# A change to a kernel

A Trainium2 kernel in raw Bass. Each change is traced through the code before it is run; then its result is given, and at the end why.

## The inputs

From the reference program:

~~~python
kernel_name = 'mk_seq_postln_d1_jaxref_r4_7253f3'
~~~

The reference program's inputs, by name, type and shape:

~~~text
L0_attn_x: float32 [8, 1024, 256]
L0_attn_Wq: float32 [256, 256]
L0_attn_bq: float32 [256]
L0_attn_Wk: float32 [256, 256]
L0_attn_bk: float32 [256]
L0_attn_Wv: float32 [256, 256]
L0_attn_bv: float32 [256]
L0_attn_Wo: float32 [256, 256]
L0_attn_bo: float32 [256]
L0_attn_ln_g: float32 [256]
L0_attn_ln_b: float32 [256]
L0_ffn_ln1_g: float32 [256]
L0_ffn_ln1_b: float32 [256]
L0_ffn_w1: float32 [1024, 256]
L0_ffn_b1: float32 [1024]
L0_ffn_ln2_g: float32 [1024]
L0_ffn_ln2_b: float32 [1024]
L0_ffn_w2: float32 [256, 1024]
L0_ffn_b2: float32 [256]
~~~

## The kernel

This version passes the check below. Parts that the changes do not touch are left out, as marked.

~~~python
from contextlib import ExitStack
import numpy as np
import concourse.bass as bass
from concourse import mybir
F32 = mybir.dt.float32
F32R = mybir.dt.float32r
ALU = mybir.AluOpType
ACT = mybir.ActivationFunctionType
AX_X = mybir.AxisListType.X
P = 128
EPS = 1e-5
ROUNDER = 1.5 * 2.0 ** 23
# ... lines 13 to 18 left out
NVEC = _at
SEEDED = (0, 1)
ATTEND_AT = (2, 3, 2, 0, 3, 2, 0, 3)
ROW = {"bq": 0, "bv": 1, "bo": 2, "b2": 3}
def wait_for(eng, semaphore, count):
    if not isinstance(count, int) or count > 0:
        eng.wait_ge(semaphore, count)
def both_halves(nc, x_tok, x_chan, wq, wk, wv, wo, w1, w2, vecs_d, rows_d, ident_d, mask_d, x1_scratch, out):
    NB, _, T, C = x_tok.shape
    N = T * P
    CH = C // P
    D = 16
    HEADS = C // D
    PAIRS = T // 2
# ... lines 33 to 38 stand in the diff
    TB = 4
    TOK = TB * P
    NK = NB * T // TB
# ... lines 42 to 51 left out
    with ExitStack() as ctx:
        def sb(name, shape, dt=F32):
            return ctx.enter_context(nc.sbuf_tensor(name, shape, dt))
        def sem(name):
            return ctx.enter_context(nc.semaphore(name))
        ring = ctx.enter_context(nc.psum_tensor("ring", [P, 4, 512], F32))
        ff_yps = ctx.enter_context(nc.psum_tensor("qps_sps_aps_then_y", [P, TB, 512], F32))
        qps, sps, aps = ff_yps[:, 0], ff_yps[:, 1], ff_yps[:, 2:4]
        vecs = sb("vecs", [P, NVEC])
        rows = sb("rows", [P, len(ROW), C])
# ... lines 62 to 67 left out
        xt = sb("xt", [P, 2, T, C])
# ... lines 69 to 72 left out
        w_hi, w_lo = sb("w_hi", [P, 2, CH, C], F32R), sb("w_lo", [P, 2, CH, C], F32R)
        wv_full, wo_full = sb("wv_full", [P, CH, C]), sb("wo_full", [P, CH, C])
# ... lines 75 to 79 left out
        bq_parts = sb("bq_parts", [P, 2, C], F32R)
        mask = sb("mask", [P, P])
        part = sb("part", [P, P], F32R)
        u_row = sb("u_row", [P, C])
        c_row = sb("c_row", [P, C])
# ... lines 85 to 109 left out
        eps = sb("eps", [P, T])
        rsZ = sb("rsZ", [P, T])
        nmr = sb("nmr", [P, T])
# ... lines 113 to 118 stand in the diff
                                                ("ff_flat", "ff_g_safe", "ff_g_all", "ff_g_inv", "ff_rho", "ff_sig"))
        ff_gain1 = sb("ff_gain1", [P, CH])
        ff_rs1 = sb("ff_rs1", [P, TB])
# ... lines 122 to 132 left out
        def dying(name, shape, dt=F32):
            return early.enter_context(nc.sbuf_tensor(name, shape, dt))
        w_raw = dying("w_raw", [P, 4, CH, C])
        xc = dying("xc", [P, CH, N])
        more = dying("more", [P, XB * TB * (C + 1) - 2 * CH * N])
        xc_hi, xc_lo, qw = [None] * 2, [None] * 2, [None] * 2
        xc_hi[0] = dying("xc_hi0", [P, CH, N], F32R)
        xc_lo[0] = dying("xc_lo0", [P, CH, N], F32R)
# ... lines 141 to 143 left out
        xc_hi[1] = dying("xc_hi1", [P, CH, N], F32R)
        xc_lo[1] = dying("xc_lo1", [P, CH, N], F32R)
        ek = dying("ek", [P, CH, N])
# ... lines 147 to 159 left out
        ff_yc = sb("ff_yc_over_xt_lo", [P, TB, C])
        ff_accp, ff_accd = sb("ff_accp_over_xt_lo", [P, TOK]), sb("ff_accd_over_xt_lo", [P, TOK])
        xt_in = [sem(f"xt_in{n}") for n in range(2)]
# ... lines 163 to 169 stand in the diff
        w_scaled = sem("w_scaled")
        w_high = [sem(f"w_high{n}") for n in range(4)]
        w_ready = [sem(f"w_ready{n}") for n in range(4)]
        bq_hi_ok, bq_ready = sem("bq_hi_ok"), sem("bq_ready")
# ... lines 174 to 178 left out
        rows_mm = sem("rows_mm")
        rows_ok = sem("rows_ok")
        xc_hi_ok, xc_lo_ok = sem("xc_hi_ok"), sem("xc_lo_ok")
        xt_hi_ok, xt_lo_ok, xt_c_ok = sem("xt_hi_ok"), sem("xt_lo_ok"), sem("xt_c_ok")
        k_mm, k_max, k_maxb, k_bias, k_exp = (sem(s) for s in ("k_mm", "k_max", "k_maxb", "k_bias", "k_exp"))
# ... lines 184 to 219 left out
        def q_bank(v):
            return aps[:, 1] if v % 2 == 0 else qps
# ... lines 222 to 227 left out
        f_raw = w_raw[:].rearrange("p n a c -> p (n a c)")
# ... lines 229 to 233 left out
        def ff_bank(k, m):
            return ring[:, (USES * k + FIRST_AT[m]) % RING]
        def ff_ht_bank(k, c):
            return ring[:, (USES * k + HT_AT[c]) % RING]
        def ff_sum_bank(k):
            return ring[:, (USES * k + SUM_AT) % RING]
# ... lines 240 to 258 stand in the diff
                    return
                wait_for(sp, z_ok, T * (b - 1))
                sp.dma_start(xt[:, b % 2], x_tok[b]).then_inc(xt_in[b % 2], 16)
            def store(b):
                if not 0 <= b < NB:
                    return
                for g in range(NG):
                    sp.wait_ge(x1_ok, T * b + GROUP * (g + 1))
                    sp.dma_start(x1_scratch[b, :, g * GROUP:(g + 1) * GROUP], z[:, g * GROUP:(g + 1) * GROUP]
                                 ).then_inc(x1_out, 16)
            def ff_load(k):
                sp.dma_start(ff_x1[:, k % XB], x1_scratch[k // 2, :, (k % 2) * TB:(k % 2 + 1) * TB]
                             ).then_inc(ff_x1_in[k % XB], 16)
            def ff_load_over(k):
                sp.wait_ge(ff_n_ok, TB * (k - XB + 1))
                sp.wait_ge(ff_x1c_ok, PIECES * (k - XB + 1))
                ff_load(k)
            def ff_store(k):
# ... lines 277 to 289 stand in the diff
                    sp.dma_start(f_raw, w2.rearrange("p a f -> p (a f)")).then_inc(f_in, 16)
                tok_load(b + 1)
                if b == 0:
                    sp.wait_ge(rows_mm, 1)
# ... lines 294 to 300 stand in the diff
            ff_load_over(XB)
            store(NB - 1)
            sp.wait_ge(x1_out, 16 * NG * NB)
# ... lines 304 to 309 left out
            for g in range(2):
                sp.wait_ge(l_act, g + 2)
                if g == 1:
                    sp.wait_ge(l_dve, 1)
                sp.dma_start(out[NB - 1, :, T - TB + 2 * g:T - TB + 2 * g + 2], ff_z[:, (NK - 1) % 2, 2 * g:2 * g + 2]
                             ).then_inc(ff_o_out[(NK - 1) % 2], 16)
            sp.wait_ge(ff_o_out[0], 8 * NK)
            sp.wait_ge(ff_o_out[1], 8 * NK + 16)
        @block.gpsimd
        def _(pool):
            nc.gpsimd.memset(nhalf[:], -0.5).then_inc(half_ok, 1)
            for n, value in enumerate((ROUNDER + 1.0, 2.0, -1.0)):
                nc.gpsimd.memset(tern_bias[:, n:n + 1], value).then_inc(half_ok, 1)
            def chan_lo(b, c):
                if not 1 <= b < NB:
# ... lines 325 to 333 stand in the diff
                ts = slice(g * GROUP, (g + 1) * GROUP)
                pool.wait_ge(xt_hi_ok, b + 1)
                wait_for(pool, xe_mm, b)
                nc.gpsimd.tensor_tensor(xt_lo[:, ts], xt[:, b % 2, ts], xt_hi[:, ts].bitcast(F32), ALU.subtract
                                        ).then_inc(xt_lo_ok, 1)
                pool.wait_ge(xt_lo_ok, NG * b + g + 1)
            def tok_c(b, g):
                if not 0 <= b < NB:
                    return
                ts = slice(g * GROUP, (g + 1) * GROUP)
                pool.wait_ge(xt_lo_ok, NG * b + g + 1)
                if b == 0:
                    pool.wait_ge(rows_ok, 2)
                nc.gpsimd.tensor_tensor(xt[:, b % 2, ts], xt[:, b % 2, ts],
                                        c_row[:].rearrange("p (o c) -> p o c", o=1).to_broadcast([P, GROUP, C]),
                                        ALU.add).then_inc(xt_c_ok, 1)
                pool.wait_ge(xt_c_ok, NG * b + g + 1)
            def q_normalise(b, g):
                if not 0 <= b < NB:
                    return
                pool.wait_ge(q_inv, NG * b + g + 1)
                v = qw[b % 2][:, g * GROUP:(g + 1) * GROUP].rearrange("p t (h d) -> p (t h) d", d=D)
                nc.gpsimd.tensor_tensor(
                    v, v, qinv[:, g].rearrange("p (h o) -> p h o", o=1).to_broadcast([P, GROUP * HEADS, D]),
                    ALU.mult).then_inc(q_norm, 1)
                pool.wait_ge(q_norm, NG * b + g + 1)
            def attention_rstd(b, g):
# ... lines 361 to 364 left out
                nc.gpsimd.tensor_tensor(veA[:, gs], mvA[:, gs, 1], eps[:, gs], ALU.add).then_inc(a_eps, 1)
                pool.wait_ge(a_eps, NG * b + g + 1)
                nc.gpsimd.tensor_tensor(rsA[:, gs], veA[:, gs], nhalf[:, gs], ALU.pow).then_inc(a_rstd, 1)
            def norm_rstd(b, g):
# ... lines 369 to 375 left out
                nc.gpsimd.tensor_tensor(veZ[:, gs], vaZ[:, gs], eps[:, gs], ALU.add).then_inc(z_eps, 1)
# ... lines 377 to 391 left out
            def ff_norm_rstd(k):
# ... lines 393 to 396 left out
                nc.gpsimd.tensor_tensor(ff_rs1[:], ff_x1[:, k % XB, :, C], nhalf[:, 0:TB], ALU.pow).then_inc(ff_n_rstd, 1)
            def ff_hidden_rstd(k):
# ... lines 399 to 401 left out
                nc.gpsimd.tensor_tensor(ff_rsH[:], ff_var[:], nhalf[:, 0:TB], ALU.pow).then_inc(ff_r_rstd, 1)
            def ff_out_rstd(k):
# ... lines 404 to 407 left out
                nc.gpsimd.tensor_tensor(ff_rsZ[:], ff_veZ[:], nhalf[:, 0:TB], ALU.pow).then_inc(ff_z_rstd, 1)
            def ff_keep_residual(k, piece):
# ... lines 410 to 418 left out
                nc.gpsimd.tensor_tensor(ff_x1c[:, k % 2, ts], ff_x1[:, k % XB, ts, 0:C],
                                        ff_c_row[:].rearrange("p (o c) -> p o c", o=1).to_broadcast([P, n, C]),
                                        ALU.add).then_inc(ff_x1c_ok, 1)
            def ff_square_sum(k, m):
# ... lines 423 to 429 left out
                a = ff_sq[:, 0] if m == 1 else ff_accp[:]
                nc.gpsimd.tensor_tensor(ff_accp[:], a, ff_sq[:, m], ALU.add).then_inc(ff_sum_p, 1)
# ... lines 432 to 440 stand in the diff
                if b in (2, 5):
                    ternary_round(b // 5, 0)
                q_normalise(b, 1)
                chan_lo(b + 2, 0)
                tok_lo(b, 0)
                tok_lo(b, 1)
                attention_rstd(b - 1, 0)
                tok_c(b, 0)
                chan_lo(b + 2, 1)
                tok_c(b, 1)
# ... lines 451 to 506 left out
            for g in range(2):
                pool.wait_ge(l_eps, g + 1)
                nc.gpsimd.tensor_tensor(l_rs[:, 2 * g:2 * g + 2], l_ve[:, 2 * g:2 * g + 2], nhalf[:, 0:2], ALU.pow
                                        ).then_inc(l_rstd, 1)
        @block.scalar
        def _(act):
# ... lines 513 to 521 stand in the diff
                               ).then_inc(w_high[n], 1)
            def fold_wo():
                act.wait_ge(w_in[3], 16)
                act.wait_ge(v_in, 16)
                for c in range(CH):
                    nc.scalar.activation(lnb_wo[:, c], wo_full[:, c], ACT.Copy, scale=vec("ln_b", c)
                                         ).then_inc(w_scaled, 1)
                act.wait_ge(w_scaled, CH)
                for c in range(CH):
                    nc.scalar.activation(wo_full[:, c], wo_full[:, c], ACT.Copy, scale=vec("ln_g", c)
                                         ).then_inc(w_scaled, 1)
            def tok_hi(b):
                if not 0 <= b < NB:
                    return
                act.wait_ge(xt_in[b % 2], 16 * (b // 2 + 1))
                wait_for(act, xe_mm, b)
                nc.scalar.copy(xt_hi[:], xt[:, b % 2]).then_inc(xt_hi_ok, 1)
            def q_exponent(b, g):
                if not 0 <= b < NB:
                    return
                act.wait_ge(q_sub, PAIRS * b + 2 * (g + 1))
                v = qw[b % 2][:, g * GROUP:(g + 1) * GROUP]
                nc.scalar.activation(v, v, ACT.Exp).then_inc(q_exp, 1)
            def k_exponent(b, c):
# ... lines 546 to 551 stand in the diff
                                     ACT.Exp, bias=kbias[:, c:c + 1], accum_out=esum[:, c:c + 1]
                                     ).then_inc(k_exp, 1)
            def q_bias(b, v):
                if not 1 <= b < NB:
                    return
                act.wait_ge(q_sub, PAIRS * b + v - 1)
                if b == 1 and v == 0:
                    act.wait_ge(bq_in, 16)
                if v == 0:
                    wait_for(act, y_out, T * (b - 2))
                nc.scalar.copy(q_bank(v).rearrange("p (a c) -> p a c", c=C),
                               rows[:, ROW["bq"]].rearrange("p (o c) -> p o c", o=1).to_broadcast([P, 2, C])
                               ).then_inc(q_seed, 1)
            def state_copy(b):
# ... lines 566 to 568 left out
                nc.scalar.copy(xe[:].rearrange("p a c -> p (a c)"), sps).then_inc(xe_ok, 1)
            def product_out(b, t):
# ... lines 571 to 575 left out
                nc.scalar.copy(z[:, t, 0:C], a_bank(b, t)[:, P:P + C]).then_inc(y_out, 1)
            def state_out(b):
# ... lines 578 to 580 left out
                nc.scalar.copy(st[:].rearrange("p a c -> p (a c)"), sps[:, 0:C]).then_inc(st_ok, 1)
            def projected_high(b):
# ... lines 583 to 585 left out
                nc.scalar.copy(r_hi[:], r_f[:]).then_inc(r_hi_ok, 1)
            def pt_high(b, n):
                if not 0 <= b < NB:
                    return
                act.wait_ge(pt_tr, PAIRS * b + n + 1)
                g, c = n // CH, n % CH
                wait_for(act, ap_mm, T * (b - 1) + GROUP * (g + 1))
                nc.scalar.copy(pt_hi[:, c, g * 512:(g + 1) * 512], ring[:, n]).then_inc(pt_hi_ok, 1)
            def et_high(b, n):
                if not 0 <= b < NB:
                    return
                act.wait_ge(et_tr, PAIRS * b + n + 1)
                nc.scalar.copy(et_hi[:, 2 * n:2 * n + 2].rearrange("p t c -> p (t c)"), ring[:, n]
                               ).then_inc(et_hi_ok, 1)
# ... lines 600 to 652 left out
            def ff_square_and_high(k, m):
# ... lines 654 to 657 left out
                if n == 0:
                    act.wait_ge(pt_tr, PAIRS * NB)
                if n == FC // 2:
                    act.wait_ge(et_tr, PAIRS * NB)
# ... lines 662 to 667 left out
                nc.scalar.copy(ff_a_hi[:, m % DEPTH], ff_bank(k, m)).then_inc(ff_hi_ok, 1)
# ... lines 669 to 674 left out
            def ff_normalise_out(k, ts):
                if not 0 <= k < NK:
                    return
                act.wait_ge(ff_z_nmr, k + 1)
# ... lines 679 to 695 stand in the diff
                q_bias(b + 1, 1)
                squares(b - 2, 1)
                state_out(b - 1)
# ... lines 699 to 701 left out
                k_exponent(b, 0)
                chan_hi(b + 2)
                tok_hi(b)
                product_out(b - 1, 0)
                q_exponent(b + 1, 0)
# ... lines 707 to 868 left out
        def _(dve):
            nc.vector.memset(ones[:], 1.0).then_inc(consts, 1)
            nc.vector.memset(part[:].bitcast(F32), 2.0 / P).then_inc(consts, 1)
            def split_lo(out, full, hi):
                return nc.vector.tensor_tensor(out, full, hi.bitcast(F32), ALU.subtract)
            def weight_low(n):
                dve.wait_ge(w_high[n], 1)
                w = w_raw[:, n].rearrange("p a c -> p (a c)")
                hi, lo = (v[:, n].rearrange("p a c -> p (a c)") for v in (w_hi, w_lo))
                split_lo(lo, w, hi).then_inc(w_ready[n], 1)
            def split_vectors():
                dve.wait_ge(v_in, 16)
                nc.vector.tensor_copy(vparts[:, :, 0], vecs[:]).then_inc(v_hi_ok, 1)
                dve.wait_ge(v_hi_ok, 1)
                split_lo(vparts[:, :, 1], vecs[:], vparts[:, :, 0]).then_inc(v_ready, 1)
            def q_maximum(b, v):
                if not 0 <= b < NB:
                    return
                dve.wait_ge(q_mm, PAIRS * b + v + 1)
                nc.vector.tensor_reduce(qmx[:, v % 2], q_bank(v).rearrange("p (h d) -> p h d", d=D), AX_X, ALU.max
                                        ).then_inc(q_max, 1)
            def q_centre(b, v):
                if not 0 <= b < NB:
                    return
                dve.wait_ge(q_max, PAIRS * b + v + 1)
                nc.vector.tensor_tensor(
                    qw[b % 2][:, 2 * v:2 * v + 2].rearrange("p t (h d) -> p (t h) d", d=D),
                    q_bank(v).rearrange("p (h d) -> p h d", d=D),
                    qmx[:, v % 2].rearrange("p (h o) -> p h o", o=1).to_broadcast([P, 2 * HEADS, D]),
                    ALU.subtract).then_inc(q_sub, 1)
            def q_denominator(b, g):
                if not 0 <= b < NB:
                    return
                dve.wait_ge(q_exp, NG * b + g + 1)
                nc.vector.tensor_reduce(qsum[:, g], qw[b % 2][:, g * GROUP:(g + 1) * GROUP].rearrange(
                    "p t (h d) -> p (t h) d", d=D), AX_X, ALU.add).then_inc(q_sum, 1)
            def q_inverse(b, g):
                if not 0 <= b < NB:
                    return
                dve.wait_ge(q_sum, NG * b + g + 1)
                nc.vector.reciprocal(qinv[:, g], qsum[:, g]).then_inc(q_inv, 1)
# ... lines 910 to 936 left out
            def k_maximum(b, c):
                if not 0 <= b < NB:
                    return
                dve.wait_ge(k_mm, CH * b + c + 1)
                nc.vector.tensor_reduce(kmx[:, c:c + 1], ring[:, 2 * c:2 * c + 2].rearrange(
                    "p a n -> p (a n)"), AX_X, ALU.max).then_inc(k_max, 1)
                dve.wait_ge(k_max, CH * b + c + 1)
                nc.vector.tensor_tensor(kbm[:, c:c + 1], kmx[:, c:c + 1], vec("bk", c), ALU.add
                                        ).then_inc(k_maxb, 1)
                dve.wait_ge(k_maxb, CH * b + c + 1)
                nc.vector.tensor_tensor(kbias[:, c:c + 1], vec("bk", c), kbm[:, c:c + 1], ALU.subtract
                                        ).then_inc(k_bias, 1)
# ... lines 949 to 1015 left out
            def pt_low(b, n):
                if not 0 <= b < NB:
                    return
                dve.wait_ge(pt_hi_ok, PAIRS * b + n + 1)
                g, c = n // CH, n % CH
                seg = slice(g * 512, (g + 1) * 512)
                split_lo(pt_lo[:, c, seg], ring[:, n], pt_hi[:, c, seg]).then_inc(pt_lo_ok, 1)
            def et_low(b, n):
                if not 0 <= b < NB:
                    return
                dve.wait_ge(et_hi_ok, PAIRS * b + n + 1)
                split_lo(et_lo[:, 2 * n:2 * n + 2].rearrange("p t c -> p (t c)"), ring[:, n],
                         et_hi[:, 2 * n:2 * n + 2].rearrange("p t c -> p (t c)")).then_inc(et_lo_ok, 1)
            def ff_split_gain():
# ... lines 1030 to 1120 left out
            def ff_residual(k, ts):
                if not 0 <= k < NK:
                    return
                for t in ts:
                    dve.wait_ge(ff_x1c_ok, PIECES * k + t * PIECES // TB + 1)
                    nc.vector.scalar_tensor_tensor(
                        out=ff_z[:, k % 2, t], in0=ff_yc[:, t], scalar=ff_gain[:, t:t + 1], in1=ff_x1c[:, k % 2, t],
                        op0=ALU.mult, op1=ALU.add).then_inc(ff_z_ok, 1)
# ... lines 1129 to 1134 left out
            def ff_out_variance(k):
# ... lines 1136 to 1142 left out
                nc.vector.tensor_scalar(ff_veZ[:], ff_mvZ[:, :, 1], EPS, None, ALU.add).then_inc(ff_z_eps, 1)
            def last_variance(g):
# ... lines 1145 to 1150 left out
                nc.vector.tensor_scalar(l_ve[:, ts], l_mv[:, ts, 1], EPS, None, ALU.add).then_inc(l_eps, 1)
            def last_shift(g):
                ts = slice(2 * g, 2 * g + 2)
# ... lines 1154 to 1156 left out
            def ff_out_shift(k):
                if not 0 <= k < NK:
                    return
                dve.wait_ge(ff_z_rstd, k + 1)
# ... lines 1161 to 1195 stand in the diff
                state(b - 1)
                if b in (2, 5):
                    ternary_scales(b // 5)
                q_inverse(b, 0)
                q_maximum(b + 1, 0)
                k_maximum(b, 0)
                projected(b - 1)
                q_centre(b + 1, 0)
# ... lines 1204 to 1213 stand in the diff
                product_stats(b - 1, 0)
                q_centre(b + 1, 2)
                q_maximum(b + 1, 3)
                q_centre(b + 1, 3)
                product_stats(b - 1, 1)
                product_stats(b - 1, 2)
                q_denominator(b + 1, 0)
                product_stats(b - 1, 3)
                product_stats(b - 1, 4)
                pt_low(b, 0)
                out_variance(b - 1, 0)
                pt_low(b, 1)
                product_stats(b - 1, 5)
                product_stats(b - 1, 6)
                et_low(b, 0)
                et_low(b, 1)
                product_stats(b - 1, 7)
                pt_low(b, 2)
                pt_low(b, 3)
                q_denominator(b + 1, 1)
# ... lines 1234 to 1241 stand in the diff
            state(NB - 2)
            q_inverse(NB - 1, 0)
            k_maximum(NB - 1, 0)
# ... lines 1245 to 1247 left out
            k_maximum(NB - 1, 1)
            ff_sum_columns()
            q_inverse(NB - 1, 1)
# ... lines 1251 to 1373 left out
            nc.vector.tensor_scalar(ff_z[:, (NK - 1) % 2, 3], ff_z[:, (NK - 1) % 2, 3], l_rs[:, 3:4], l_shift[:, 3:4],
                                    ALU.mult, ALU.add).then_inc(l_dve, 1)
# ... lines 1376 to 1382 stand in the diff
                for dst, src in ((sps[:, 0:C], wo_full), (aps[:, 0, 0:C], lnb_wo[:])):
                    for c in range(CH):
                        last = nc.tensor.matmul(dst, ones[:], src[:, c], start=(c == 0), stop=(c == CH - 1))
                last.then_inc(rows_mm, 1)
            def weight_sums(n):
                pe.wait_ge(f_abs, 2 * n + 2)
                pe.wait_ge(y_out, T * (3 * n) + 7)
                for h in range(2):
                    last = nc.tensor.matmul(aps[:, 0, 0:1], ones[:], wabs[:, n, h:h + 1], start=(h == 0), stop=(h == 1))
                last.then_inc(f_sum, 1)
            def ternary_bias():
                pe.wait_ge(v_ready, 1)
                pe.wait_ge(f_tern, 4)
                pe.wait_ge(q_sub, PAIRS * NB)
                j = VEC["ln1_b"][0]
                for m in range(FC):
                    for c in range(CH):
                        last = nc.tensor.matmul(qps[:, 2 * m:2 * m + 2], t1[:, c, m * P:(m + 1) * P],
                                                vparts[:, j + c], start=(m == 0 and c == 0), stop=(c == CH - 1),
                                                skip_group_check=True)
                last.then_inc(f_bias, 1)
            def ternary_rows(first, last):
# ... lines 1405 to 1407 left out
                for n in range(first, last):
                    h, m = n // FC, n % FC
                    for piece in range(2):
                        j = VEC[("ln2_g", "ln2_b")[h]][0] + m
                        mm = nc.tensor.matmul(
                            qps[:, h * C:(h + 1) * C], vparts[:, j, piece:piece + 1].to_broadcast([P, P]),
                            t2[:, m], start=(n == 0 and piece == 0),
# ... lines 1415 to 1442 stand in the diff
            pe.wait_ge(w_ready[1], 1)
# ... lines 1444 to 1450 stand in the diff
                    ms, ns = slice(m * P, (m + 1) * P), slice(h * 512, (h + 1) * 512)
                    for w, a in split3(w_hi[:, 1, c, ms], w_lo[:, 1, c, ms],
                                       xc_hi[b % 2][:, c, ns], xc_lo[b % 2][:, c, ns]):
                        last = nc.tensor.matmul(ring[:, 2 * m + h], w, a, start=(n == 0), stop=(n == 5))
                        n += 1
                if h == 1:
                    last.then_inc(k_mm, 1)
            def state_product(b):
# ... lines 1459 to 1461 left out
                if b == 0:
                    pe.wait_ge(w_in[2], 16)
                for d in range(CH):
                    ds = slice(d * P, (d + 1) * P)
                    for a in range(CH):
                        last = nc.tensor.matmul(sps[:, d * C + d * P:d * C + (d + 1) * P], xe[:, a, ds],
                                                wv_full[:, a, ds], start=(d == 0 and a == 0), stop=(a == CH - 1),
                                                skip_group_check=True)
                last.then_inc(s_mm, 1)
            def state_transpose(b):
# ... lines 1472 to 1474 left out
                for c in range(CH):
                    s0, s1 = s_cols(c)
                    last = nc.tensor.transpose(sps[:, c * P:(c + 1) * P], r_f[:, c, s0:s1], ident[:])
                last.then_inc(st_tr, 1)
            def state_project(b):
# ... lines 1480 to 1482 left out
                for c in range(CH):
                    last = nc.tensor.matmul(sps[:, c * C:(c + 1) * C], st[:, c], wo_full[:, c], start=(c == 0), stop=True,
                                            skip_group_check=True)
                last.then_inc(m_mm, 1)
            def attend(b, t):
# ... lines 1488 to 1490 left out
                if t == 0:
                    pe.wait_ge(r_lo_ok, b + 1)
                    if b == 0:
                        pe.wait_ge(rows_ok, 2)
                    if b in (1, 4):
                        pe.wait_ge(f_mean, b // 4 + 1)
                if t % GROUP == 0:
                    pe.wait_ge(pt_lo_ok, PAIRS * b + CH * (g + 1))
                if t in (1, 3) and b + 2 < NB:
                    pe.wait_ge(q_sub, PAIRS * (b + 2) + (3 if t == 1 else 4))
# ... lines 1501 to 1503 left out
                for c in range(CH):
                    out = a_bank(b, t)[:, c * P:c * P + RW]
                    for k, (l, r) in enumerate(split3(pt_hi[:, c, ts], pt_lo[:, c, ts],
                                                      r_hi[:, c], r_lo[:, c])):
                        last = nc.tensor.matmul(out, l, r, start=(c == 0 and k == 0),
                                                stop=(c == CH - 1 and k == 2), skip_group_check=True)
                last.then_inc(ap_mm, 1)
            def state_sum(b, n):
                if not 0 <= b < NB:
                    return
                pe.wait_ge(et_lo_ok, PAIRS * b + n + 1)
                if n % 2 == 0:
# ... lines 1516 to 1521 stand in the diff
                        for k, (x, e) in enumerate(split3(xt_hi[:, t, as_], xt_lo[:, t, as_],
                                                          et_hi[:, t], et_lo[:, t])):
                            last = nc.tensor.matmul(
                                sps[:, a * C:(a + 1) * C], x, e, start=(t == 0 and a == 0 and k == 0),
                                stop=(t == T - 1 and k == 2), skip_group_check=True)
                if n == PAIRS - 1:
                    last.then_inc(xe_mm, 1)
            def q_transposes(b, n):
                if not 0 <= b < NB:
                    return
                g, c = n // CH, n % CH
                if b == 0 and n == 0:
                    pe.wait_ge(m_in, 32)
                pe.wait_ge(k_exp, CH * b + n // 2 + 1)
                pe.wait_ge(q_norm, NG * b + g + 1)
                for j in range(GROUP):
                    last = nc.tensor.transpose(ring[:, n, j * P:(j + 1) * P],
                                               qw[b % 2][:, g * GROUP + j, c * P:(c + 1) * P], ident[:])
                last.then_inc(pt_tr, 1)
            def e_transposes(b, n):
                if not 0 <= b < NB:
                    return
                pe.wait_ge(pt_lo_ok, PAIRS * b + n + 1)
                pe.wait_ge(k_exp, CH * (b + 1))
                for h in range(2):
                    for c in range(CH):
                        t = 2 * n + h
                        last = nc.tensor.transpose(ring[:, n, h * C + c * P:h * C + (c + 1) * P],
                                                   ek[:, c, t * P:(t + 1) * P], ident[:])
                last.then_inc(et_tr, 1)
# ... lines 1552 to 1554 left out
            def ff_transposes(k, c):
# ... lines 1556 to 1558 left out
                if k == 0 and c == 0:
                    pe.wait_ge(et_lo_ok, PAIRS * (NB - 1) + 1)
                if k == 0 and c == 1:
                    pe.wait_ge(et_lo_ok, PAIRS * (NB - 1) + 3)
                if k == 1 and c == 0:
                    pe.wait_ge(et_lo_ok, PAIRS * (NB - 1) + 4)
# ... lines 1565 to 1570 left out
                for t in range(TB):
                    last = nc.tensor.transpose(ff_ht_bank(k, c)[:, t * P:(t + 1) * P], ff_xn[:, t, c * P:(c + 1) * P],
                                               ident[:])
                last.then_inc(ff_ht_tr, 1)
            def ff_sum_transposes(k):
# ... lines 1576 to 1582 left out
                for t in range(TB):
                    last = nc.tensor.transpose(ff_sum_bank(k)[:, t * P:(t + 1) * P], ff_accd[:, t * P:(t + 1) * P],
                                               ident[:])
                last.then_inc(ff_r_tr, 1)
            def ff_first(k, m):
# ... lines 1588 to 1623 left out
                if k == 0 and m == 0:
                    pe.wait_ge(et_lo_ok, PAIRS * (NB - 1) + 2)
# ... lines 1626 to 1630 left out
            def ff_second(k, m):
# ... lines 1632 to 1638 left out
                for t in range(TB):
                    if m == 0:
                        wait_for(pe, ff_yc_ok, TB * (k - 1) + t + 1)
                    if k == 0 and m == 0:
                        if t == 0:
                            pe.wait_ge(q_sub, PAIRS * NB)
# ... lines 1645 to 1647 left out
                        else:
                            pe.wait_ge(y_out, T * NB - 3 + t)
                    for j, a in enumerate((ff_a_hi, ff_a_lo)):
# ... lines 1651 to 1657 stand in the diff
                state_product(b - 1)
                k_product(b, 0, 1)
                q_product(b + 1, 0)
                state_transpose(b - 1)
                k_product(b, 1, 0)
# ... lines 1663 to 1670 stand in the diff
                q_transposes(b, 1)
                q_product(b + 1, 3)
                attend(b - 1, 1)
# ... lines 1674 to 1677 left out
                q_transposes(b, 2)
                e_transposes(b, 0)
                attend(b - 1, 6)
                e_transposes(b, 1)
# ... lines 1682 to 1776 left out
def program(nc, a, out):
    NB, _, T, C = a["x_tok"].shape
# ... lines 1779 to 1782 left out
def kernel(**inputs):
# ... lines 1784 to 1787 left out
    B, N, C = x.shape
    T = N // P
    x_tok = x.reshape(B, P, T, C)
# ... lines 1791 to 1817 left out
~~~

## The check

Each version is built for the chip and then run in the instruction-level simulator with its race detector on. The run must end, and the outputs must be finite and agree with the reference within bounds. A version can fail by a data race, a semaphore race, a deadlock, NaN or inf, wrong values, a read of memory that it has not written, or a refusal by the build. The simulator fills memory that was never written with NaN and refuses most reads of bytes that still belong to an earlier tile.

## Change 1, to the kernel above

~~~diff
--- before.py
+++ after.py
@@ -33,6 +33,8 @@
     GROUP = 4
     NG = T // GROUP
     HALF = N // 2
+    FIRST = ((0, N // 4), (N // 4, N // 2), (N // 2, N))
+    SPARKS = 20
     F = w1.shape[2]
     FC = F // P
     RW = C + P
@@ -113,6 +115,7 @@
         nhalf = sb("nhalf", [P, T])
         fence = sb("fence", [P, 1])
         tern_bias = sb("tern_bias", [P, 3])
+        spark = sb("spark", [P, 1])
         ff_xn = sb("ff_xn", [P, TB, C])
         ff_g_hi = sb("ff_g_hi", [P, FC], F32R)
         ff_flat, ff_g_safe, ff_g_all, ff_g_inv, ff_rho, ff_sig = (sb(n, [P, FC]) for n in
@@ -163,7 +166,8 @@
         xc_in = sem("xc_in")
         bq_in, rows_in = sem("bq_in"), sem("rows_in")
         first_in = [sem(f"first_in{h}") for h in range(2)]
-        first_hi_ok = sem("first_hi_ok")
+        first_hi_ok, first_lo_ok = sem("first_hi_ok"), sem("first_lo_ok")
+        second_in = sem("second_in")
         w_in = [sem(f"w_in{n}") for n in range(4)]
         v_in, m_in = sem("v_in"), sem("m_in")
         consts, half_ok = sem("consts"), sem("half_ok")
@@ -240,19 +244,22 @@
         block = ctx.enter_context(nc.Block())
         @block.sync
         def _(sp):
-            sp.dma_start(w_raw[:, 0], wq).then_inc(w_in[0], 16)
+            def first_load(h):
+                half = slice(h * HALF, (h + 1) * HALF)
+                sp.dma_start(xc[:, :, half], x_chan[0][:, :, half]).then_inc(first_in[h], 16)
+            first_load(0)
             sp.dma_start(rows[:, 0], rows_d[:, 0]).then_inc(bq_in, 16)
-            for h in range(2):
-                sp.dma_start(xc[:, :, h * HALF:(h + 1) * HALF], x_chan[0][:, :, h * HALF:(h + 1) * HALF]
-                             ).then_inc(first_in[h], 16)
-            sp.dma_start(w_raw[:, 1], wk).then_inc(w_in[1], 16)
-            sp.dma_start(vecs[:], vecs_d).then_inc(v_in, 16)
-            sp.dma_start(wv_full[:], wv).then_inc(w_in[2], 16)
+            first_load(1)
+            sp.dma_start(ek[:], x_chan[1]).then_inc(second_in, 16)
             sp.dma_start(wo_full[:], wo).then_inc(w_in[3], 16)
+            sp.dma_start(xt[:, 0], x_tok[0]).then_inc(xt_in[0], 16)
             def chan_load(b):
-                if not 0 <= b < NB:
-                    return
-                sp.wait_ge(xc_lo_ok, CH * b)
+                if not 2 <= b < NB:
+                    return
+                if b == 2:
+                    sp.wait_ge(first_lo_ok, len(FIRST))
+                else:
+                    sp.wait_ge(xc_lo_ok, CH * (b - 1))
                 sp.dma_start(xc[:], x_chan[b]).then_inc(xc_in, 16)
             def tok_load(b):
                 if not 0 <= b < NB:
@@ -277,13 +284,14 @@
                 dst = out[k // 2, :, (k % 2) * TB:(k % 2 + 1) * TB]
                 sp.wait_ge(ff_o_ok, TB * (k + 1))
                 sp.dma_start(dst, ff_z[:, k % 2]).then_inc(ff_o_out[k % 2], 16)
-            chan_load(1)
-            sp.dma_start(xt[:, 0], x_tok[0]).then_inc(xt_in[0], 16)
+            chan_load(2)
+            sp.dma_start(wv_full[:], wv).then_inc(w_in[2], 16)
             sp.dma_start(ident[:], ident_d).then_inc(m_in, 16)
             sp.dma_start(mask[:], mask_d).then_inc(m_in, 16)
             sp.dma_start(rows[:, 1:], rows_d[:, 1:]).then_inc(rows_in, 16)
             for b in range(NB):
-                chan_load(b + 2)
+                if b >= 1:
+                    chan_load(b + 2)
                 store(b - 2)
                 if b == 4:
                     sp.wait_ge(f_tern, 4)
@@ -294,7 +302,7 @@
                     sp.dma_start(f_raw, w1.rearrange("p a f -> p (a f)")).then_inc(f_in, 16)
             sp.wait_ge(x1_out, 16 * NG * (NB - 2))
             sp.wait_ge(f_tern, 8)
-            sp.wait_ge(xc_lo_ok, CH * NB)
+            sp.wait_ge(xc_lo_ok, CH * (NB - 1))
             for k in range(XB):
                 ff_load(k)
             store(NB - 2)
@@ -325,9 +333,10 @@
                     return
                 pool.wait_ge(xc_hi_ok, b)
                 wait_for(pool, k_mm, CH * (b - 1))
-                nc.gpsimd.tensor_tensor(xc_lo[b % 2][:, c], xc[:, c], xc_hi[b % 2][:, c].bitcast(F32), ALU.subtract
+                raw = ek if b == 1 else xc
+                nc.gpsimd.tensor_tensor(xc_lo[b % 2][:, c], raw[:, c], xc_hi[b % 2][:, c].bitcast(F32), ALU.subtract
                                         ).then_inc(xc_lo_ok, 1)
-                pool.wait_ge(xc_lo_ok, CH * b + c + 1)
+                pool.wait_ge(xc_lo_ok, CH * (b - 1) + c + 1)
             def tok_lo(b, g):
                 if not 0 <= b < NB:
                     return
@@ -432,9 +441,29 @@
             nc.gpsimd.memset(inv_c[:], 1.0 / C).then_inc(half_ok, 1)
             nc.gpsimd.memset(eps[:], EPS).then_inc(half_ok, 1)
             pool.wait_ge(half_ok, 6)
+            pool.wait_ge(bq_in, 16)
+            for h in range(2):
+                nc.gpsimd.tensor_copy(bq_parts[:, h], rows[:, ROW["bq"]]).then_inc(bq_hi_ok, 1)
+            pool.wait_ge(bq_hi_ok, 2)
+            for h in range(2):
+                nc.gpsimd.tensor_tensor(bq_parts[P // 2:, h], rows[P // 2:, ROW["bq"]],
+                                        bq_parts[P // 2:, h].bitcast(F32), ALU.subtract).then_inc(bq_ready, 1)
+                pool.wait_ge(bq_ready, h + 1)
+            pool.wait_ge(w_high[1], 1)
+            nc.gpsimd.tensor_tensor(w_lo[:, 1], w_raw[:, 1], w_hi[:, 1].bitcast(F32), ALU.subtract
+                                    ).then_inc(w_ready[1], 1)
+            pool.wait_ge(w_ready[1], 1)
             chan_lo(1, 0)
             chan_lo(1, 1)
-            for b in range(NB - 1):
+            q_normalise(0, 0)
+            tok_lo(0, 0)
+            q_normalise(0, 1)
+            tok_lo(0, 1)
+            chan_lo(2, 0)
+            chan_lo(2, 1)
+            tok_c(0, 0)
+            tok_c(0, 1)
+            for b in range(1, NB - 1):
                 norm_rstd(b - 2, 0)
                 norm_rstd(b - 2, 1)
                 q_normalise(b, 0)
@@ -513,9 +542,12 @@
             def chan_hi(b):
                 if not 1 <= b < NB:
                     return
-                act.wait_ge(xc_in, 16 * b)
-                wait_for(act, k_mm, CH * (b - 1))
-                nc.scalar.copy(xc_hi[b % 2][:], xc[:]).then_inc(xc_hi_ok, 1)
+                if b == 1:
+                    act.wait_ge(second_in, 16)
+                else:
+                    act.wait_ge(xc_in, 16 * (b - 1))
+                    act.wait_ge(k_mm, CH * (b - 1))
+                nc.scalar.copy(xc_hi[b % 2][:], ek[:] if b == 1 else xc[:]).then_inc(xc_hi_ok, 1)
             def weight_high(n):
                 act.wait_ge(w_in[n], 16)
                 nc.scalar.copy(w_hi[:, n].rearrange("p a c -> p (a c)"), w_raw[:, n].rearrange("p a c -> p (a c)")
@@ -546,6 +578,8 @@
                 if not 0 <= b < NB:
                     return
                 act.wait_ge(k_bias, CH * b + c + 1)
+                if b == 0:
+                    act.wait_ge(xc_lo_ok, c + 1)
                 wait_for(act, et_tr, PAIRS * b)
                 wait_for(act, e_inv, CH * b)
                 nc.scalar.activation(ek[:, c], ring[:, 2 * c:2 * c + 2].rearrange("p a n -> p (a n)"),
@@ -679,17 +713,36 @@
                 for t in ts:
                     nc.scalar.activation(ff_z[:, k % 2, t], ff_z[:, k % 2, t], ACT.Identity, bias=ff_nmr[:, t:t + 1],
                                          scale=ff_rsZ[:, t:t + 1]).then_inc(ff_o_ok, 1)
+            act.dma_start(vecs[:], vecs_d).then_inc(v_in, 16)
+            act.dma_start(w_raw[:, 0], wq).then_inc(w_in[0], 16)
+            act.dma_start(w_raw[:, 1], wk).then_inc(w_in[1], 16)
             act.wait_ge(half_ok, 6)
-            for h in range(2):
-                half = slice(h * HALF, (h + 1) * HALF)
-                act.wait_ge(first_in[h], 16)
-                nc.scalar.copy(xc_hi[0][:, :, half], xc[:, :, half]).then_inc(first_hi_ok, 1)
+            nc.scalar.activation(spark[:], nhalf[:, 0:1], ACT.Exp)
+            for n, (t0, t1_) in enumerate(FIRST):
+                act.wait_ge(first_in[n // 2], 16)
+                nc.scalar.copy(xc_hi[0][:, :, t0:t1_], xc[:, :, t0:t1_]).then_inc(first_hi_ok, 1)
             weight_high(1)
-            fold_wo()
             chan_hi(1)
             q_exponent(0, 0)
+            fold_wo()
+            q_bias(1, 0)
             q_exponent(0, 1)
-            for b in range(NB - 1):
+            q_bias(1, 1)
+            tok_hi(0)
+            k_exponent(0, 0)
+            chan_hi(2)
+            k_exponent(0, 1)
+            pt_high(0, 0)
+            pt_high(0, 1)
+            q_exponent(1, 0)
+            et_high(0, 0)
+            et_high(0, 1)
+            pt_high(0, 2)
+            pt_high(0, 3)
+            et_high(0, 2)
+            et_high(0, 3)
+            q_exponent(1, 1)
+            for b in range(1, NB - 1):
                 q_bias(b + 1, 0)
                 state_copy(b - 1)
                 squares(b - 2, 0)
@@ -1161,35 +1214,50 @@
                 wait_for(dve, ff_o_ok, TB * k)
                 nc.vector.scalar_tensor_tensor(out=ff_nmr[:], in0=ff_mvZ[:, :, 0], scalar=-1.0, in1=ff_rsZ[:],
                                                op0=ALU.mult, op1=ALU.mult).then_inc(ff_z_nmr, 1)
+            def folded_rows_out():
+                dve.wait_ge(rows_mm, 1)
+                nc.vector.tensor_copy(u_row[:], sps[:, 0:C]).then_inc(rows_ok, 1)
+                nc.vector.tensor_tensor(c_row[:], aps[:, 0, 0:C], rows[:, ROW["bo"]], ALU.add).then_inc(rows_ok, 1)
+            split_vectors()
+            ff_split_gain()
             dve.wait_ge(w_in[0], 16)
             nc.vector.tensor_copy(w_hi[:, 0].rearrange("p a c -> p (a c)"), w_raw[:, 0].rearrange("p a c -> p (a c)")
                                   ).then_inc(w_high[0], 1)
             weight_low(0)
-            dve.wait_ge(bq_in, 16)
-            for h in range(2):
-                nc.vector.tensor_copy(bq_parts[:, h], rows[:, ROW["bq"]]).then_inc(bq_hi_ok, 1)
-            dve.wait_ge(bq_hi_ok, 2)
-            for h in range(2):
-                split_lo(bq_parts[P // 2:, h], rows[P // 2:, ROW["bq"]], bq_parts[P // 2:, h]).then_inc(bq_ready, 1)
-            for h in range(2):
-                half = slice(h * HALF, (h + 1) * HALF)
-                dve.wait_ge(first_hi_ok, h + 1)
-                split_lo(xc_lo[0][:, :, half], xc[:, :, half], xc_hi[0][:, :, half]).then_inc(xc_lo_ok, 1)
-            weight_low(1)
-            for v in range(2):
+            for n, (t0, t1_) in enumerate(FIRST):
+                dve.wait_ge(first_hi_ok, n + 1)
+                split_lo(xc_lo[0][:, :, t0:t1_], xc[:, :, t0:t1_], xc_hi[0][:, :, t0:t1_]
+                         ).then_inc(first_lo_ok, 1)
+            for v in range(PAIRS):
                 q_maximum(0, v)
                 q_centre(0, v)
-            split_vectors()
-            q_maximum(0, 2)
-            q_centre(0, 2)
             q_denominator(0, 0)
-            q_maximum(0, 3)
-            q_centre(0, 3)
-            def folded_rows_out():
-                dve.wait_ge(rows_mm, 1)
-                nc.vector.tensor_copy(u_row[:], sps[:, 0:C]).then_inc(rows_ok, 1)
-                nc.vector.tensor_tensor(c_row[:], aps[:, 0, 0:C], rows[:, ROW["bo"]], ALU.add).then_inc(rows_ok, 1)
-            for b in range(NB - 1):
+            q_inverse(0, 0)
+            k_maximum(0, 0)
+            q_denominator(0, 1)
+            q_inverse(0, 1)
+            k_maximum(0, 1)
+            q_maximum(1, 0)
+            q_centre(1, 0)
+            q_maximum(1, 1)
+            pt_low(0, 0)
+            pt_low(0, 1)
+            dve.wait_ge(rows_in, 16)
+            folded_rows_out()
+            q_centre(1, 1)
+            et_low(0, 0)
+            et_low(0, 1)
+            pt_low(0, 2)
+            pt_low(0, 3)
+            q_maximum(1, 2)
+            q_centre(1, 2)
+            et_low(0, 2)
+            et_low(0, 3)
+            q_maximum(1, 3)
+            q_centre(1, 3)
+            q_denominator(1, 0)
+            q_denominator(1, 1)
+            for b in range(1, NB - 1):
                 residual(b - 2, 0)
                 residual(b - 2, 1)
                 e_inverse(b - 1)
@@ -1204,10 +1272,6 @@
                 q_maximum(b + 1, 1)
                 projected_low(b - 1)
                 k_maximum(b, 1)
-                if b == 0:
-                    q_denominator(0, 1)
-                    dve.wait_ge(rows_in, 16)
-                    folded_rows_out()
                 q_inverse(b, 1)
                 q_centre(b + 1, 1)
                 q_maximum(b + 1, 2)
@@ -1234,8 +1298,6 @@
                 et_low(b, 2)
                 et_low(b, 3)
                 out_variance(b - 1, 1)
-                if b == 0:
-                    ff_split_gain()
             residual(NB - 3, 0)
             residual(NB - 3, 1)
             e_inverse(NB - 2)
@@ -1376,7 +1438,8 @@
         @block.tensor
         def _(pe):
             pe.wait_ge(consts, 2)
-            pe.wait_ge(bq_ready, 2)
+            for n in range(SPARKS):
+                nc.tensor.matmul(ring[:, 0, 0:P], part[:], part[:], start=True, stop=True)
             pe.wait_ge(w_ready[0], 1)
             def folded_wo_rows():
                 pe.wait_ge(w_scaled, 2 * CH)
@@ -1415,28 +1478,36 @@
                             stop=(m == FC - 1 and piece == 1), skip_group_check=True)
                 if last == 2 * FC:
                     mm.then_inc(f_rows, 1)
+            def q_bias_row(v, start):
+                return nc.tensor.matmul(q_bank(v), part[:], bq_parts[:].rearrange("p a c -> p (a c)"), start=start,
+                                        stop=not start, skip_group_check=True)
             def q_product(b, v):
                 if not 0 <= b < NB:
                     return
                 if b == 0:
-                    pe.wait_ge(xc_lo_ok, 1 + v // 2)
+                    pe.wait_ge(first_lo_ok, min(v + 1, len(FIRST)))
                 elif v == 0:
-                    pe.wait_ge(xc_lo_ok, CH * (b + 1))
+                    pe.wait_ge(xc_lo_ok, CH * b)
                     wait_for(pe, y_out, T * (b - 2))
                 if b >= 1 and v in SEEDED:
                     pe.wait_ge(q_seed, len(SEEDED) * (b - 1) + v + 1)
                 else:
                     wait_for(pe, q_sub, PAIRS * b + v - 1)
-                    nc.tensor.matmul(q_bank(v), part[:], bq_parts[:].rearrange("p a c -> p (a c)"), start=True,
-                                     stop=False, skip_group_check=True)
+                    if b >= 1:
+                        q_bias_row(v, True)
                 for h in range(2):
                     ts = slice((2 * v + h) * P, (2 * v + h + 1) * P)
                     out = q_bank(v)[:, h * C:(h + 1) * C]
                     for c in range(CH):
                         for k, (a, w) in enumerate(split3(xc_hi[b % 2][:, c, ts], xc_lo[b % 2][:, c, ts],
                                                           w_hi[:, 0, c], w_lo[:, 0, c])):
-                            last = nc.tensor.matmul(out, a, w, start=False, stop=(c == CH - 1 and k == 2),
+                            last = nc.tensor.matmul(out, a, w, start=(b == 0 and h == 0 and c == 0 and k == 0),
+                                                    stop=(b >= 1 and c == CH - 1 and k == 2),
                                                     skip_group_check=True)
+                if b == 0:
+                    if v == 0:
+                        pe.wait_ge(bq_ready, 2)
+                    last = q_bias_row(v, False)
                 last.then_inc(q_mm, 1)
             for v in range(PAIRS):
                 q_product(0, v)
@@ -1444,7 +1515,12 @@
             def k_product(b, m, h):
                 if not 0 <= b < NB:
                     return
-                pe.wait_ge(xc_lo_ok, CH * (b + 1))
+                if b == 0:
+                    if m == 0 and h == 0:
+                        pe.wait_ge(w_ready[1], 1)
+                    pe.wait_ge(first_lo_ok, len(FIRST))
+                else:
+                    pe.wait_ge(xc_lo_ok, CH * b)
                 wait_for(pe, et_lo_ok, PAIRS * (b - 1) + 2 * m + h + 1)
                 n = 0
                 for c in range(CH):
@@ -1516,6 +1592,8 @@
                     pe.wait_ge(xt_lo_ok, NG * b + n // 2 + 1)
                 if n == 0:
                     wait_for(pe, m_cent, CH * b)
+                    if b == 0:
+                        pe.wait_ge(rows_ok, 2)
                 for t in (2 * n, 2 * n + 1):
                     for a in range(CH):
                         as_ = slice(a * P, (a + 1) * P)
@@ -1651,7 +1729,28 @@
                         last = nc.tensor.matmul(ff_yps[:, t, 0:C + 2], a[:, m % DEPTH, t * P:(t + 1) * P], ff_w2[:, m],
                                                 start=(m == 0 and j == 0), stop=(m == FC - 1 and j == 1))
                 last.then_inc(ff_y_mm, 1)
-            for b in range(NB - 1):
+            k_product(0, 0, 0)
+            k_product(0, 0, 1)
+            k_product(0, 1, 0)
+            k_product(0, 1, 1)
+            q_product(1, 0)
+            q_product(1, 1)
+            q_transposes(0, 0)
+            q_transposes(0, 1)
+            folded_wo_rows()
+            q_product(1, 2)
+            e_transposes(0, 0)
+            e_transposes(0, 1)
+            q_transposes(0, 2)
+            q_transposes(0, 3)
+            q_product(1, 3)
+            state_sum(0, 0)
+            e_transposes(0, 2)
+            e_transposes(0, 3)
+            state_sum(0, 1)
+            state_sum(0, 2)
+            state_sum(0, 3)
+            for b in range(1, NB - 1):
                 if b in (2, 5):
                     weight_sums(b // 5)
                 k_product(b, 0, 0)
@@ -1663,8 +1762,6 @@
                 state_project(b - 1)
                 q_product(b + 1, 1)
                 k_product(b, 1, 1)
-                if b == 0:
-                    folded_wo_rows()
                 q_product(b + 1, 2)
                 attend(b - 1, 0)
                 q_transposes(b, 0)
~~~

### Trace

1. Hunks in order.
- Constants: FIRST = (0,N/4),(N/4,N/2),(N/2,N); SPARKS = 20. New buffer `spark` [P,1]; new semaphores `first_lo_ok`, `second_in`.
- SP: batch 0's channels load in halves, batch 1's channels go into `ek`, `xc` is next loaded for batch 2; wq, wk and vecs move to the ACT queue; `xc_lo_ok` thresholds drop by CH.
- Pool: `chan_lo` reads `ek` for b=1; the bq split and `w_lo[:,1]` move here; batch 0's trip is unrolled.
- ACT: `chan_hi`, `k_exponent` get new waits; `spark` Exp; trip 0 unrolled.
- DVE: `first_lo_ok` chunks; `split_vectors`, `ff_split_gain` go first; trip 0 unrolled.
- PE: 20 spark matmuls on ring bank 0; batch 0's bias row goes last; waits re-based; trip 0 unrolled.

2. Thirds of batch 0. N is 1024 with T=8, as two 512-column halves and ring banks imply. ACT waits `first_in[n // 2]`: indices 0,0,1, which matches 0-256, 256-512, 512-1024. DVE waits `first_hi_ok` n+1 and increments `first_lo_ok`. PE v=0 reads tokens 0-255 after count 1, v=1 reads 256-511 after 2, v=2 and 3 wait 3 through `min(v + 1, len(FIRST))`. The hi halves are covered through DVE's wait. Correct.

3. Is `xc_lo_ok` consistently re-based? Its only printed increments are now Pool's `chan_lo`, b=1..NB-1, one per c; Pool waits CH*(b-1)+c+1 after each. PE waits CH*b: batch 1 needs 2, batch 2 needs 4. SP `chan_load(3)` waits 4, so batch 2's low parts are done before xc is replaced, and these waited on `xc_hi_ok`. `chan_load(2)` waits `first_lo_ok` 3, behind both ACT's and DVE's reads. `xc_in` counts from batch 2: 16*(b-1)=16. The tail CH*(NB-1) is the full total. One engine increments, so no mixed count.

4. xc_hi[0] reuse. `chan_hi(2)` waits k_mm 2: batch 0's four k products are issued after its q products, and the skill page on TensorE states matmuls complete in program order. `chan_lo(2)` waits the same. xc_hi[1] is first written by `chan_hi(1)`. Nothing open.

5. Can `k_exponent(0, c)` overwrite `ek` while batch 1 is still being read? ACT's own copy raises `xc_hi_ok`; Pool waits it, subtracts `ek[:, c]`, raises `xc_lo_ok`. ACT waits `xc_lo_ok, c + 1`; c=0 needs 1, c=1 needs 2. Both readers and the DMA (`second_in`) are behind that wait. Ordered.

6. Accumulation in `q_product(0, v)`. start is set only at h=0, c=0, k=0, which clears the whole bank's bits; h=1's first matmul finds clear bits and overwrites. `q_bias_row(v, False)` then adds over all 512 columns. Are bits set for the ACT seed of batch 1? Every column was written by matmuls, so yes, the seed in `q_bias(1, 0)` is accumulated onto. It waits q_sub 3 (v=2 centred, last user of `aps[:, 1]`); `q_bias(1, 1)` waits 4 for qps. PE waits q_seed 1 and 2.

7. bq parts. Pool waits bq_in, copies both halves, waits `bq_hi_ok` 2, overwrites partitions 64-127 with the remainder, raises `bq_ready` twice. PE waits 2 at v=0 before the row. part is 2/128, so 64 copies of hi plus 64 of lo give hi+lo. SBUF operands only, so Pool may touch them. Pool's `w_lo[:,1]` waits `w_high[1]`; PE waits `w_ready[1]`. Sparks read `part` after consts 2; their bank 0 is next written by PE itself with start. The ACT spark reads nhalf after half_ok 6 = 1+3+1+1.

8. Is w_raw overwritten early? SP waits `rows_mm` 1 before f_raw. PE reaches `folded_wo_rows` after its waits on `w_ready[0]` and `w_ready[1]`, which follow DVE's, ACT's and Pool's reads. Safe with Pool as reader.

9. Folded rows. They land in sps and aps[:,0]. DVE waits rows_in and rows_mm, reads both, raises rows_ok to 2. The next sps writer is `state_sum(0, 0)`, earlier than attend; the added `pe.wait_ge(rows_ok, 2)` orders it after DVE's reads. Where `lnb_wo` is declared is left out, so whether it shares bytes cannot be judged.

10. Deadlock walk over the unrolled trip.
- PE: k products need first_lo 3 and w_ready[1]. `q_product(1,0)` needs xc_lo 2 and q_seed 1; ACT gives the seed after q_sub 3, with `fold_wo` needing only DMAs.
- `q_transposes(0,0)` needs k_exp 1 and q_norm 1. DVE: q_exp 1 then q_inverse, `k_maximum(0,0)` on k_mm 1. ACT: tok_hi on xt_in, then Exp. Pool: q_normalise(0,0) after chan_lo(1). All reachable.
- DVE then waits q_mm 5, given before the transposes, then pt_hi_ok 1. ACT has `chan_hi(2)` before it: xc_in 16 and k_mm 2, both independent of DVE's later work.
- `q_product(1,2)` needs q_sub 5 (centre(1,0)), done before pt_low. DVE's folded rows need rows_mm, issued after `q_transposes(0,1)`. `q_centre(1,1)` brings q_sub to 6.
- ACT `q_exponent(1,0)` needs 6, reached before DVE waits et_hi_ok 1. `e_transposes(0,0)` needs pt_lo 1, already given.
- `q_product(1,3)` needs 6; `state_sum(0,0)` needs et_lo 1, xt_lo 1, rows 2. Pool's `tok_lo(0,0)` is ahead of chan_lo(2). `e_transposes(0,2)` needs pt_lo 3, which DVE gives before waiting q_mm 7.
- DVE waits et_hi_ok 3, 4, then q_mm 8, then q_exp 3 and 4; ACT's last wait q_sub 8 comes from centre(1,3). SP waits rows_mm, then chan_load(3) at xc_lo 4. No cycle.

11. Calls lost or doubled? Trip 0's b-1 and b-2 calls return at once. Printed b=0 calls reappear once: inverse, k maximum, q of batch 1, pt/et, denominators of batch 1, tok_lo, tok_c. The loop then starts at 1.

12. Later reuse. In trip 1 `q_inverse(1,0)` overwrites qinv: DVE's earlier pt_low waits chain through pt_tr to q_norm 1 and 2. et_hi is rewritten on et_tr 5, issued on PE after `state_sum(0,3)`. k_product(1) waits et_lo 1..4 per ring bank. Ordered.

13. `ff_split_gain` now runs second on DVE, right after `split_vectors`. Its body is left out; a wait in it on later work would hang, but no printed line shows one. Space grows by one tiny buffer and two semaphores.

14. Weighing: no printed fault was found. The riskiest new access is batch 1 staged in `ek`, closed by `act.wait_ge(xc_lo_ok, c + 1)`; the sps reuse is closed by rows_ok. Residual doubt lies in the unseen body of `ff_split_gain` and the placement of `lnb_wo`. The forecast is that the version passes.

Verdict before the run: it passes the check (chance of passing: 84 in 100).

### Result

The version passed the check. It also gave the right result on a Trainium2 chip.

## Why change 1 passed

A near version failed with a semaphore race:

~~~text
SemaphoreRace: Pool (I-225) increments semaphore 147:xc_lo_ok from 2 to 3 and is not ordered after PE (I-5451)'s wait for it >= 1, which can be met by DVE (I-3137) (incremented it to 1) and also by this update: on hardware the wait may pass after either.
~~~

From that version to this one (the hunks that bear on the fault; 3 others are left out):

~~~diff
--- before.py
+++ after.py
@@ -257,5 +257,8 @@
                 if not 2 <= b < NB:
                     return
-                sp.wait_ge(xc_lo_ok, CH if b == 2 else CH * b)
+                if b == 2:
+                    sp.wait_ge(first_lo_ok, len(FIRST))
+                else:
+                    sp.wait_ge(xc_lo_ok, CH * (b - 1))
                 sp.dma_start(xc[:], x_chan[b]).then_inc(xc_in, 16)
             def tok_load(b):
@@ -300,5 +303,5 @@
             sp.wait_ge(x1_out, 16 * NG * (NB - 2))
             sp.wait_ge(f_tern, 8)
-            sp.wait_ge(xc_lo_ok, CH * NB)
+            sp.wait_ge(xc_lo_ok, CH * (NB - 1))
             for k in range(XB):
                 ff_load(k)
@@ -334,5 +337,5 @@
                 nc.gpsimd.tensor_tensor(xc_lo[b % 2][:, c], raw[:, c], xc_hi[b % 2][:, c].bitcast(F32), ALU.subtract
                                         ).then_inc(xc_lo_ok, 1)
-                pool.wait_ge(xc_lo_ok, CH * b + c + 1)
+                pool.wait_ge(xc_lo_ok, CH * (b - 1) + c + 1)
             def tok_lo(b, g):
                 if not 0 <= b < NB:
@@ -577,5 +580,5 @@
                 act.wait_ge(k_bias, CH * b + c + 1)
                 if b == 0:
-                    act.wait_ge(xc_lo_ok, CH + c + 1)
+                    act.wait_ge(xc_lo_ok, c + 1)
                 wait_for(act, et_tr, PAIRS * b)
                 wait_for(act, e_inv, CH * b)
@@ -1225,5 +1228,5 @@
                 dve.wait_ge(first_hi_ok, n + 1)
                 split_lo(xc_lo[0][:, :, t0:t1_], xc[:, :, t0:t1_], xc_hi[0][:, :, t0:t1_]
-                         ).then_inc(first_lo_ok if n == 0 else xc_lo_ok, 1)
+                         ).then_inc(first_lo_ok, 1)
             for v in range(PAIRS):
                 q_maximum(0, v)
@@ -1483,10 +1486,7 @@
                     return
                 if b == 0:
-                    if v == 0:
-                        pe.wait_ge(first_lo_ok, 1)
-                    else:
-                        pe.wait_ge(xc_lo_ok, 1 + v // 2)
+                    pe.wait_ge(first_lo_ok, min(v + 1, len(FIRST)))
                 elif v == 0:
-                    pe.wait_ge(xc_lo_ok, CH * (b + 1))
+                    pe.wait_ge(xc_lo_ok, CH * b)
                     wait_for(pe, y_out, T * (b - 2))
                 if b >= 1 and v in SEEDED:
@@ -1516,5 +1516,10 @@
                 if not 0 <= b < NB:
                     return
-                pe.wait_ge(xc_lo_ok, CH * (b + 1))
+                if b == 0:
+                    if m == 0 and h == 0:
+                        pe.wait_ge(w_ready[1], 1)
+                    pe.wait_ge(first_lo_ok, len(FIRST))
+                else:
+                    pe.wait_ge(xc_lo_ok, CH * b)
                 wait_for(pe, et_lo_ok, PAIRS * (b - 1) + 2 * m + h + 1)
                 n = 0
~~~

The easiest place to break was `xc_lo_ok`. In the near version it was shared: DVE's split used `.then_inc(first_lo_ok if n == 0 else xc_lo_ok, 1)`, so DVE took it to 1 and 2, and Pool's `chan_lo` took it to 3 and 4. PE's wait for at least 1 is likely `pe.wait_ge(xc_lo_ok, 1 + v // 2)` at v = 1. Nothing printed made Pool's step from 2 to 3 follow that wait, or follow the DVE increment that the wait counted, so the message says either DVE's or Pool's update could meet it. That rule comes from the message.

Here every chunk of batch 0 uses `.then_inc(first_lo_ok, 1)`, counted 1 to 3 by DVE alone. Among printed lines only `chan_lo`, on Pool, raises `xc_lo_ok`. The waits moved with it: `chan_load(2)` and batch 0's products use `first_lo_ok`, later products `CH * b`, the tail `CH * (NB - 1)`. `act.wait_ge(xc_lo_ok, c + 1)` still guards `ek`.

The near version's message does not name `sps`. Where that version called `folded_rows_out()`, and whether its `state_sum(0, 0)` waited on `rows_ok`, is not shown in the printed hunks. Here `pe.wait_ge(rows_ok, 2)` orders `state_sum(0, 0)` after DVE's read of `sps`. A call placed after `et_low(0, 3)`, with that wait, would likely deadlock (not run), since `e_transposes(0, 2)` follows `state_sum(0, 0)`.

The trace in hindsight. The forecast was right. Step 3 decided it: `xc_lo_ok` has one incrementing engine and every threshold is re-based; steps 5 and 9 close the `ek` and `sps` reuse.

A false phrase, in step 10: "fold_wo needing only DMAs". It also has `act.wait_ge(w_scaled, CH)`, met by ACT's own CH earlier increments, so the conclusion stands.

Step 13 left `ff_split_gain` open; the finished run shows that its early call does not hang. Step 9's doubt about `lnb_wo` showed no fault in the run. Step 11's claim that trip 0's calls for earlier batches return at once rests partly on left-out bodies, such as `state`.

To carry over. When a producer of the first batch is split into finer chunks, check that each increment which an intermediate wait does not count is ordered after that wait or after the increments that it counts, and re-base every wait on it when some increments move to a new semaphore.
